# Earlier placement of the list-building matmuls of the top-k selection inside the shared MLP's steps

A Trainium2 kernel in raw Bass, reviewed for correctness before it was run.

## The reference

~~~python
import numpy as np
import jax
import jax.numpy as jnp
def _softmax(x, axis=-1):
    return jax.nn.softmax(x, axis=axis)
def _gelu(x):
    return jax.nn.gelu(x, approximate=True)
def _silu(x):
    return jax.nn.silu(x)
def _sigmoid(x):
    return jax.nn.sigmoid(x)
def _layernorm(x, axis=-1, eps=1e-05):
    m = jnp.mean(x, axis=axis, keepdims=True)
    v = jnp.var(x, axis=axis, keepdims=True)
    return (x - m) / jnp.sqrt(v + eps)
def _scatter_add(tgt, idx, src, axis=0):
    return tgt.at[idx].add(src)
def _segment_sum(src, seg, n):
    return jax.ops.segment_sum(src, seg, n)
kernel_name = 'mk_sandwich_d1_jaxref_r4_12094c'
def setup_inputs(seed: int=0):
    np.random.seed(seed)
    _w = jnp.asarray
    def _L0_attn_setup():
        import jax, jax.numpy as jnp
        import numpy as np
        N_HEAD = 16
        HEAD_SIZE = 256
        EMBED = 256
        MULTI_HEAD_SIZE = HEAD_SIZE // N_HEAD
        B, S = (4, 512)
        key = jax.random.key(seed)
        k1, k2, k3, k4 = jax.random.split(key, 4)
        x = jax.random.normal(k1, (B, S, EMBED), dtype=jnp.float32)
        w_qkv = jax.random.normal(k2, (3 * HEAD_SIZE, EMBED), dtype=jnp.float32) * 0.02
        w_proj = jax.random.normal(k3, (EMBED, HEAD_SIZE), dtype=jnp.float32) * 0.02
        b_proj = jax.random.normal(k4, (EMBED,), dtype=jnp.float32) * 0.02
        return {'x': x, 'w_qkv': w_qkv, 'w_proj': w_proj, 'b_proj': b_proj}
    _L0_attn_in = _L0_attn_setup()
    def _L0_ffn_setup():
        import jax, jax.numpy as jnp
        import numpy as np
        E = 16
        F_C = 2.0
        D = 256
        I = 4 * D
        IS = 2 * D
        B, S = (4, 256)
        key = jax.random.key(seed)
        ks = jax.random.split(key, 8)
        w = 0.02
        return {'hidden_states': jax.random.normal(ks[0], (B, S, D), dtype=jnp.float32), 'gate_w': jax.random.normal(ks[1], (E, D), dtype=jnp.float32) * w, 'Wg': jax.random.normal(ks[2], (E, I, D), dtype=jnp.float32) * w, 'Wu': jax.random.normal(ks[3], (E, I, D), dtype=jnp.float32) * w, 'Wd': jax.random.normal(ks[4], (E, D, I), dtype=jnp.float32) * w, 'Sg': jax.random.normal(ks[5], (IS, D), dtype=jnp.float32) * w, 'Su': jax.random.normal(ks[6], (IS, D), dtype=jnp.float32) * w, 'Sd': jax.random.normal(ks[7], (D, IS), dtype=jnp.float32) * w}
    _L0_ffn_in = _L0_ffn_setup()
    _d = {'L0_attn_x': _L0_attn_in['x'], 'L0_attn_w_qkv': _L0_attn_in['w_qkv'], 'L0_attn_w_proj': _L0_attn_in['w_proj'], 'L0_attn_b_proj': _L0_attn_in['b_proj'], 'L0_ffn_gate_w': _L0_ffn_in['gate_w'], 'L0_ffn_Wg': _L0_ffn_in['Wg'], 'L0_ffn_Wu': _L0_ffn_in['Wu'], 'L0_ffn_Wd': _L0_ffn_in['Wd'], 'L0_ffn_Sg': _L0_ffn_in['Sg'], 'L0_ffn_Su': _L0_ffn_in['Su'], 'L0_ffn_Sd': _L0_ffn_in['Sd']}
    _x0 = _d['L0_attn_x']
    _d['L0_attn_x'] = jax.random.normal(jax.random.fold_in(jax.random.key(seed), 1), (8, 1024, 256), dtype=_x0.dtype)
    del _x0
    return _d
def reference(L0_attn_x, L0_attn_w_qkv, L0_attn_w_proj, L0_attn_b_proj, L0_ffn_gate_w, L0_ffn_Wg, L0_ffn_Wu, L0_ffn_Wd, L0_ffn_Sg, L0_ffn_Su, L0_ffn_Sd):
    def _L0_attn_ref(x, w_qkv, w_proj, b_proj):
        import jax, jax.numpy as jnp
        import numpy as np
        N_HEAD = 16
        HEAD_SIZE = 256
        EMBED = 256
        MULTI_HEAD_SIZE = HEAD_SIZE // N_HEAD
        B, S = (4, 512)
        qkv = jnp.einsum('bse,he->bsh', x, w_qkv)
        q, k, v = jnp.split(qkv, 3, axis=-1)
        scale = 1.0 / np.sqrt(MULTI_HEAD_SIZE).astype(np.float32)
        scores = jnp.einsum('bqh,bkh->bqk', q, k) * scale
        probs = jax.nn.softmax(scores, axis=-1)
        out = jnp.einsum('bqk,bkh->bqh', probs, v)
        Bn, Sn, H = out.shape
        out = jnp.swapaxes(out, 1, 2).reshape(Bn, Sn, H)
        out = jnp.einsum('bsh,eh->bse', out, w_proj) + b_proj
        return out
    def _L0_ffn_ref(hidden_states, gate_w, Wg, Wu, Wd, Sg, Su, Sd):
        import jax, jax.numpy as jnp
        import numpy as np
        E = 16
        F_C = 2.0
        D = 256
        I = 4 * D
        IS = 2 * D
        B, S = (4, 256)
        b, s, d = hidden_states.shape
        T = b * s
        C = int(T * F_C / E)
        flat_x = hidden_states.reshape(T, d)
        logits = flat_x @ gate_w.T
        scores = jax.nn.softmax(logits, axis=-1).T
        topk_weight, topk_idx = jax.lax.top_k(scores, C)
        xg = flat_x[topk_idx]
        g = jnp.einsum('ecd,eid->eci', xg, Wg)
        u = jnp.einsum('ecd,eid->eci', xg, Wu)
        h = jax.nn.gelu(g, approximate=False) * u
        eo = jnp.einsum('eci,edi->ecd', h, Wd)
        eo = eo * topk_weight[..., None]
        flat_out = jnp.zeros_like(flat_x).at[topk_idx.reshape(-1)].add(eo.reshape(-1, d))
        out = flat_out.reshape(b, s, d)
        sg = hidden_states @ Sg.T
        su = hidden_states @ Su.T
        shared = jax.nn.gelu(sg, approximate=False) * su @ Sd.T
        return out + shared
    x = L0_attn_x
    x = x + _layernorm(_L0_attn_ref(_layernorm(x, axis=-1), L0_attn_w_qkv, L0_attn_w_proj, L0_attn_b_proj), axis=-1)
    x = x + _layernorm(_L0_ffn_ref(_layernorm(x, axis=-1), L0_ffn_gate_w, L0_ffn_Wg, L0_ffn_Wu, L0_ffn_Wd, L0_ffn_Sg, L0_ffn_Su, L0_ffn_Sd), axis=-1)
    return x
_drawn_inputs = setup_inputs
def setup_inputs(seed=0):
    import zlib
    import numpy as np
    out = dict(_drawn_inputs(seed))
    spreads = {}
    factors = {}
    for name, (base, spread) in spreads.items():
        noise = np.random.default_rng([zlib.crc32(name.encode()), seed]).standard_normal(out[name].shape)
        drawn = base * np.exp(spread * noise) if base else spread * noise
        out[name] = jnp.asarray(drawn.astype(out[name].dtype))
    for name, factor in factors.items():
        out[name] = (out[name] * factor).astype(out[name].dtype)
    return out
~~~

## The kernel before

This version passed the check below.

Parts that the change does not touch are left out, as marked.

~~~python
import numpy as np
from contextlib import ExitStack
import concourse.bass as bass
from concourse import mybir
F32 = mybir.dt.float32
F32R = mybir.dt.float32r
BF16 = mybir.dt.bfloat16
I32 = mybir.dt.int32
ALU = mybir.AluOpType
ACT = mybir.ActivationFunctionType
AX = mybir.AxisListType
NB, S, D = 8, 1024, 256
T = NB * S
P = 128
E = 16
CAP = 2 * T // E
I_EXP, I_SH = 4 * D, 2 * D
KD = D // P
NT = S // P
NU = T // 512
ROW = D + E
EPS = 1e-5
XS = 4
GROUPS, GE = 4, 4
# ... lines 25 to 50 left out
def setup(nc, io, c):
    with ExitStack() as ctx:
        sb = lambda n, s, d=F32: ctx.enter_context(nc.sbuf_tensor(n, s, d))
        raw = {n: sb("raw_" + n, [P, KD, D]) for n in ("wq", "wk", "wv", "wp")}
        mf = sb("mf", [P, KD, D])
        ps = ctx.enter_context(nc.psum_tensor("ps_m", [P, KD, 512], F32))
        sem = lambda n: ctx.enter_context(nc.semaphore(n))
# ... lines 58 to 98 left out
def attention(nc, io, c):
    with ExitStack() as ctx:
        sb = lambda n, s, d=F32: ctx.enter_context(nc.sbuf_tensor(n, s, d))
        pair = lambda n, s: (sb(n + "_hi", s, F32R), sb(n + "_lo", s, F32R))
        X = sb("X", [P, XS, NT, D])
# ... lines 104 to 106 left out
        V = pair("V", [P, NT, D])
        Pr = sb("Pr", [P, 2, S])
        PT = pair("PT", [P, 2, NT, P])
        O = pair("O", [P, NT, D])
        Y = sb("Y", [P, NT, D])
        XNB = sb("XNB", [P, NT, ROW])
        xn2T = sb("xn2T", [P, KD, S])
        LT = sb("LT", [E, S])
# ... lines 115 to 121 left out
        psS = ctx.enter_context(nc.psum_tensor("psS", [P, 4, 512], F32))
        psPT = ctx.enter_context(nc.psum_tensor("psPT", [P, S], F32))
        psO = ctx.enter_context(nc.psum_tensor("psO", [P, 512], F32))
        psL = ctx.enter_context(nc.psum_tensor("psL", [P, 512], F32))
        sem = lambda n: ctx.enter_context(nc.semaphore(n))
# ... lines 127 to 363 left out
                elif R.post:
                    for f in (norm_y, norm_x1):
                        for h in range(2):
                            f(r, h)
            rounds(a, body)
        def stats(v, src, n, part):
            if part < 2:
                for t in range(4 * part, 4 * part + 4):
                    i = v.bn_stats(st[n][:, t, :], src(t))
                return i
            if part == 2:
                v.drain()
                for t in range(NT):
                    v.bn_aggr(mv[n][:, t, :], st[n][:, t, :])
                v.drain()
            return layernorm_scale(v, part - 2, mv[n], ve[:, :], rs[n][:, :], shift[n][:, :], tmp[:, :], NT)
        @blk.vector
        def _(v):
            v.wait_ge(s_x, 16)
            for part in range(4):
                i = stats(v, lambda t: X[:, 0, t, :], 0, part)
            i.then_inc(s_r1, 1)
            def body(R):
                r = R.r
                if R.attn:
                    for k in range(4):
                        dk, ht = k % 2, k // 2
                        wait(v, s_xh, 4 * r + k + 1)
                        hi = xnT[0][:, dk, ht * 512:(ht + 1) * 512].rearrange("d (p j) -> d j p", j=4)
                        lo = xnT[1][:, dk, ht * 512:(ht + 1) * 512].rearrange("d (p j) -> d j p", j=4)
                        v.tensor_tensor(lo, psS[:, k, :].rearrange("d (j p) -> d j p", j=4), hi.bitcast(F32),
                                        ALU.subtract).then_inc(s_xl, 1)
                if R.post:
                    for k in range(4):
                        hm, jp = k // 2, k % 2
                        wait(v, s_y, 4 * (r - 1) + k + 1)
                        t = 4 * hm + 2 * jp
                        v.tensor_tensor(Y[:, t:t + 2, :], psS[:, k, :].rearrange("p (t c) -> p t c", t=2),
                                        c.bias[:, :].unsqueeze(1).to_broadcast([P, 2, D]), ALU.add).then_inc(s_yb, 1)
                if R.attn:
                    for k in range(4):
                        m, h = k % 2, k // 2
                        wait(v, s_th, 4 * r + k + 1)
                        v.tensor_tensor(tT[1][:, m, h * 512:(h + 1) * 512], psS[:, k, :],
                                        tT[0][:, m, h * 512:(h + 1) * 512].bitcast(F32), ALU.subtract).then_inc(s_tl, 1)
                    for k in range(4):
                        wait(v, s_vh, 4 * r + k + 1)
                        v.tensor_tensor(V[1][:, 2 * k:2 * k + 2, :], psS[:, k, :].rearrange("p (t c) -> p t c", t=2),
                                        V[0][:, 2 * k:2 * k + 2, :].bitcast(F32), ALU.subtract).then_inc(s_vl, 1)
                def gate_shift():
                    wait(v, s_lg, r - 1)
                    lg = psL[:, 0:NT * E].rearrange("p (t e) -> p t e", t=NT)
                    v.tensor_reduce(gmax[:, :], lg, AX.X, ALU.max)
                    v.drain()
                    v.tensor_tensor(SM[:, :, :], lg, gmax[:, :].unsqueeze(2).to_broadcast([P, NT, E]),
                                    ALU.subtract).then_inc(s_sm, 1)
                def gate_scores():
                    wait(v, s_sme, r - 1)
                    v.tensor_reduce(gsum[:, :], SM[:, :, :], AX.X, ALU.add)
                    v.drain()
                    v.reciprocal(gsum[:, :], gsum[:, :])
                    v.drain()
                    v.tensor_tensor(XNB[:, :, D:ROW], SM[:, :, :], gsum[:, :].unsqueeze(2).to_broadcast([P, NT, E]), ALU.mult)
                    v.drain()
                    v.tensor_copy(c.SC[:, :, bass.ds(2 * (r - 2), 2), :].rearrange("p j h e -> p h j e"),
                                  XNB[:, :, D:ROW].rearrange("p (h j) e -> p h j e", h=2)).then_inc(s_sc, 1)
                def ln_next(part):
                    if part == 0:
                        wait(v, s_x, 16 * (r + 2))
                    i = stats(v, lambda t: X[:, (r + 1) % XS, t, :], 0, part)
                    if part == 3:
                        i.then_inc(s_r1, 1)
                def ln_y(part):
                    if part == 0:
                        v.drain()
                    i = stats(v, lambda t: Y[:, t, :], 1, part)
                    if part == 3:
                        i.then_inc(s_ry, 1)
                def ln_x1(part):
                    if part < 2:
                        wait(v, s_x1, 2 * (r - 1) + part + 1)
                    i = stats(v, lambda t: X[:, (r - 1) % XS, t, :], 2, part)
                    if part == 3:
                        i.then_inc(s_r2, 1)
                tasks = {}
                if R.post:
                    tasks |= {(0, 1): (ln_y, 0), (1, 0): (ln_y, 1), (2, 0): (ln_y, 2), (2, 1): (ln_y, 3),
                              (6, 0): (ln_x1, 0), (6, 1): (ln_x1, 1), (7, 0): (ln_x1, 2), (7, 1): (ln_x1, 3)}
                if R.ln_next:
                    tasks |= {(3, 0): (ln_next, 0), (3, 1): (ln_next, 1), (4, 0): (ln_next, 2), (4, 1): (ln_next, 3)}
                def task(step, side):
                    if (step, side) in tasks:
                        f, part = tasks[step, side]
                        f(part)
                if R.gate:
                    gate_shift()
                for step in range(NT + 3 if R.attn else 0):
                    i0, i1, i3 = step, step - 1, step - 3
                    if i3 >= 0:
                        wait(v, s_oh, 8 * r + i3 + 1)
                        v.scalar_tensor_tensor(O[1][:, i3, :], psO[:, 0:D], rinv[:, i3:i3 + 1], O[0][:, i3, :].bitcast(F32),
                                               ALU.mult, ALU.subtract).then_inc(s_ol, 1)
                    if i0 < NT:
                        wait(v, s_s, 8 * r + i0 + 1)
                        b = 2 * (i0 % 2)
                        v.tensor_reduce(negmax[:, i0:i0 + 1], psS[:, b:b + 2, :].rearrange("p a c -> p (a c)"), AX.X, ALU.max,
                                        negate=True).then_inc(s_max, 1)
                    task(step, 0)
                    if 0 <= i1 < NT:
                        wait(v, s_exp, 8 * r + i1 + 1)
                        v.reciprocal(rinv[:, i1:i1 + 1], rowsum[:, i1:i1 + 1]).then_inc(s_ri, 1)
                        for h in range(2):
                            wait(v, s_pth, 2 * (8 * r + i1) + h + 1)
                            v.tensor_tensor(PT[1][:, i1 % 2, 4 * h:4 * h + 4, :],
                                            psPT[:, h * 512:(h + 1) * 512].rearrange("p (t c) -> p t c", t=4),
                                            PT[0][:, i1 % 2, 4 * h:4 * h + 4, :].bitcast(F32), ALU.subtract).then_inc(s_ptl, 1)
                    task(step, 1)
                    if step == 1 and R.gate:
                        gate_scores()
                if not R.attn:
                    if R.gate:
                        gate_scores()
                    if R.post:
                        for part in range(4):
                            ln_y(part)
                        for part in range(4):
                            ln_x1(part)
            rounds(v, body)
        @blk.gpsimd
        def _(g):
            def add_x(r):
                for h in range(2):
                    wait(g, s_yn, 2 * (r - 1) + h + 1)
                    x = X[:, (r - 1) % XS, 4 * h:4 * h + 4, :]
                    g.tensor_tensor(x, x, Y[:, 4 * h:4 * h + 4, :], ALU.add).then_inc(s_x1, 1)
            def body(R):
                r = R.r
                if R.post:
                    add_x(r)
            rounds(g, body)
SL = 32
NG = NU * E
SC_N = 4 * NG
CW = SC_N // GROUPS // 2
NBIT = 30
class TopK:
    FIRST_COUNT = 3
    MASKS = FIRST_COUNT + 31
    CHUNKS = MASKS + 7
    def __init__(self, nc, io, c, sb, sem, ps):
        self.io, self.c, self.ps = io, c, ps
        self.SCT = sb("SCT", [P, SC_N])
        self.junk = sb("junk", [P, SC_N], BF16)
        self.cnt = sb("cnt", [P, 1])
        self.off, self.cand, self.BT = sb("off", [P, 1], I32), sb("cand", [P, 1], I32), sb("BT", [P, NBIT + 4], I32)
        self.same = sb("same", [P, P])
        self.mcol, self.mrow = sb("mcol", [P, P], I32), sb("mrow", [P, 1], I32)
        self.mcolf, self.mrowf = sb("mcolf", [P, P]), sb("mrowf", [P, 1])
        self.ones, self.incl, self.strict, self.identb = (sb(n, [P, P], BF16) for n in ("ones", "incl", "strict", "identb"))
        self.MT = sb("MT", [P, 2, SC_N], BF16)
        self.MK = sb("MK", [P, 4, 2, NG], BF16)
        self.RK = sb("RK", [P, 4, 2, NG])
        self.tot = [sb(f"tot{n}", [P, 2, NU, E]) for n in range(2)]
        self.PRE = sb("PRE", [P, 2, NG])
        self.digit = sb("digit", [P, SC_N], I32)
        self.LO, self.HI = (sb(n, [P, GROUPS, SC_N // GROUPS], BF16) for n in ("LO", "HI"))
        self.TV, self.TVi = sb("TV", [P, SC_N // GROUPS], BF16), sb("TVi", [P, SC_N // GROUPS], I32)
        self.pcol_i, self.pcol = sb("pcol_i", [P, 1], I32), sb("pcol", [P, 1])
        self.VI = sb("VI", [P, SL, CW], BF16)
        self.lo1 = sb("lo1", [P, 2, CW // GE, SL, GE], BF16)
        self.hi1 = sb("hi1", [P, SL, CW], BF16)
        self.val = sb("val", [P, 2, 2, SL, CW], BF16)
        self.vi, self.vu, self.vj = (sb(n, [P, 2, GE * SL], I32) for n in ("vi", "vu", "vj"))
        self.LS = sb("LS", [P, GROUPS, GE, SL], I32)
        self.s_const, self.s_sct, self.s_scv = sem("s_const"), sem("s_sct"), sem("s_scv")
        self.s_cnt, self.s_sum = sem("s_cnt"), sem("s_sum")
        self.s_mask, self.s_mt, self.s_mk = sem("s_mask"), sem("s_mt"), sem("s_mk")
        self.s_tot, self.s_totc, self.s_rank, self.s_rkc = sem("s_tot"), sem("s_totc"), sem("s_rank"), sem("s_rkc")
        self.s_dig, self.s_digc = sem("s_dig"), sem("s_digc")
        self.s_lo1, self.s_hi1 = sem("s_lo1"), sem("s_hi1")
        self.s_val, self.s_val_pool = sem("s_val"), sem("s_val_pool")
        self.s_mul, self.s_dec, self.s_ls = sem("s_lmul"), sem("s_dec"), sem("s_ls")
        self.s_lst = sem("s_lst")
        H = SL // 2
        M = self.MASKS
        self.vec = {2: [self.v_const], M: [self.v_masks], M + 2: [self.v_prefix], M + 3: [self.v_ahead],
                    M + 4: [self.v_rank], M + 5: [self.v_slot], M + 6: [self.v_slot2, self.v_digits]}
        self.act = {1: [self.a_sct], M + 1: [self.a_mk], M + 2: [self.a_tot, lambda a: self.a_rank(a, (0,))],
                    M + 3: [lambda a: self.a_rank(a, (1, 2))], M + 3.5: [lambda a: self.a_rank(a, (3,))],
                    M + 6: [self.a_digits]}
        self.pe = {1: [self.p_sct], M + 1: [self.p_masks], M + 2: [self.p_tot, lambda e: self.p_rank(e, (0,))],
                   M + 3: [lambda e: self.p_rank(e, (1, 2))], M + 3.5: [lambda e: self.p_rank(e, (3,))]}
        put = lambda table, step, f: table.setdefault(step, []).append(f)
        places = [x for s in range(self.CHUNKS, 4 * self.CHUNKS) for x in [s] + [s + 0.5] * (4 if s % 4 == 1 else 0)]
        later = lambda place, n: sorted(set(x for x in places if x > place))[n - 1]
        for k in range(2 * GROUPS):
            at = lambda piece: places[5 * k + piece]
            for h in range(2):
                put(self.vec, at(h), lambda v, k=k, h=h: self.v_lo1(v, k, h))
                put(self.vec, at(2 + h), lambda v, k=k, h=h: self.v_hi1(v, k, h))
                put(self.pe, later(at(4), 2 + h), lambda e, k=k, h=h: self.p_lists(e, k, h))
            put(self.vec, at(4), lambda v, k=k: self.v_val(v, k))
            if k % 2:
                put(self.act, later(at(4), 4), lambda a, k=k: self.a_dec(a, k // 2))
                put(self.vec, later(at(4), 4), lambda v, k=k: self.v_dec(v, k // 2))
    def run(self, table, eng, step, rest=False):
        for s in sorted(table):
            if (s > step) if rest else (s == step):
                for f in table[s]:
                    f(eng)
    def pool(self, g):
        g.iota(self.mcol[:, :], [[1, P]], base=0, channel_multiplier=0)
        g.iota(self.mrow[:, :], [[0, 1]], base=0, channel_multiplier=1)
        g.iota(self.pcol_i[:, :], [[0, 1]], base=0, channel_multiplier=1)
        g.iota(self.TVi[:, :], [[NU, 4], [1, NU], [0, GE]], base=0, channel_multiplier=0)
        g.memset(self.ones[:, :], 1.0)
        for i in range(NBIT + 4):
            g.memset(self.BT[:, i:i + 1], 1 << (NBIT - 1 - i) if i < NBIT else 0)
        for v in range(SL):
            g.memset(self.VI[:, v, :], float(v))
        g.drain().then_inc(self.s_const, 1)
        for k in range(2 * GROUPS):
            if k >= 2:
                g.wait_ge(self.s_mul, 2 * (k - 1))
            g.wait_ge(self.s_hi1, 2 * k + 2)
            g.tensor_tensor(self.val[:, k % 2, 1, SL // 2:SL, :], self.hi1[:, SL // 2:SL, :], self.tile_numbers(k, SL // 2),
                            ALU.mult).then_inc(self.s_val_pool, 1)
    def cols(self, k):
        return k // 2, slice(k % 2 * CW, (k % 2 + 1) * CW)
    def tile_numbers(self, k, n):
        return self.TV[:, self.cols(k)[1]].unsqueeze(1).to_broadcast([P, n, CW])
    def count(self, v, i):
        v.tensor_scalar(self.junk[:, :], self.SCT[:, :], self.cand[:, 0:1].bitcast(F32), 0.0, ALU.is_ge, ALU.add,
                        accum_out=self.cnt[:, 0:1]).then_inc(self.s_cnt, 1)
    def sum(self, pe, i):
        wait(pe, self.s_cnt, i + 1)
        pe.matmul(self.ps[:, 0, 0:1], self.same[:, :], self.cnt[:, 0:1], start=True, stop=True).then_inc(self.s_sum, 1)
    def update(self, v, i):
        wait(v, self.s_sum, i + 1)
        v.scalar_tensor_tensor(self.off[:, :], self.ps[:, 0, 0:1], float(CAP), self.BT[:, bass.ds(i, 1)], ALU.is_lt, ALU.mult)
        v.drain()
        v.scalar_tensor_tensor(self.cand[:, :], self.cand[:, :], self.BT[:, bass.ds(i + 1, 1)], self.off[:, :],
                               ALU.bitwise_or, ALU.bitwise_xor)
        v.drain()
    def vec_step(self, v, s):
        first, n = self.FIRST_COUNT, self.MASKS
        if not isinstance(s, int):
            self.update(v, s - first - 1)
            self.count(v, s - first)
            return
        if first < s < n:
            self.update(v, s - first - 1)
        if first <= s < n:
            self.count(v, s - first)
        self.run(self.vec, v, s)
    def pe_middle(self, pe, s):
        if not isinstance(s, int) or self.FIRST_COUNT < s - 1 < self.MASKS:
            self.sum(pe, s - self.FIRST_COUNT - 2)
    def pe_step(self, pe, s):
        if isinstance(s, int):
            self.run(self.pe, pe, s)
    def act_step(self, a, s):
        if isinstance(s, int):
            self.run(self.act, a, s)
    def p_sct(self, pe):
        for h in range(2):
            for j in range(4):
                i = pe.transpose(self.ps[:, h, j * P:(j + 1) * P], self.c.SC[:, j, 8 * h:8 * h + 8, :].rearrange("p u e -> p (u e)"),
                                 self.c.ident[:, :])
        i.then_inc(self.s_sct, 1)
    def a_sct(self, a):
        a.wait_ge(self.s_sct, 1)
        a.activation(self.SCT[:, :], self.ps[:, :, :].rearrange("p h c -> p (h c)"), ACT.Copy).then_inc(self.s_scv, 1)
    def v_const(self, v):
        v.wait_ge(self.s_const, 1)
        v.tensor_copy(self.mcolf[:, :], self.mcol[:, :])
        v.tensor_copy(self.mrowf[:, :], self.mrow[:, :])
        v.tensor_copy(self.pcol[:, :], self.pcol_i[:, :])
        v.tensor_copy(self.TV[:, :], self.TVi[:, :])
        v.tensor_copy(self.identb[:, :], self.c.ident[:, :])
        v.tensor_copy(self.cand[:, :], self.BT[:, 0:1])
        v.drain()
        v.tensor_scalar(self.incl[:, :], self.mcolf[:, :], self.mrowf[:, 0:1], None, ALU.is_ge)
        v.tensor_scalar(self.strict[:, :], self.mcolf[:, :], self.mrowf[:, 0:1], None, ALU.is_gt)
        v.tensor_scalar(self.mcol[:, :], self.mcol[:, :], E - 1, None, ALU.bitwise_and)
        v.tensor_scalar(self.mrow[:, :], self.mrow[:, :], E - 1, None, ALU.bitwise_and)
        v.drain()
        v.tensor_copy(self.mcolf[:, :], self.mcol[:, :])
        v.tensor_copy(self.mrowf[:, :], self.mrow[:, :])
        v.drain()
        v.tensor_scalar(self.same[:, :], self.mcolf[:, :], self.mrowf[:, 0:1], None, ALU.is_equal)
        v.wait_ge(self.s_scv, 1)
        v.drain()
    def v_masks(self, v):
        thr = self.cand[:, 0:1].bitcast(F32)
        v.tensor_scalar(self.MT[:, 0, :], self.SCT[:, :], thr, None, ALU.is_gt)
        v.tensor_scalar(self.MT[:, 1, :], self.SCT[:, :], thr, None, ALU.is_equal).then_inc(self.s_mask, 1)
    def p_masks(self, pe):
        pe.wait_ge(self.s_mask, 1)
        for k in range(2):
            out = self.ps[:, k, :].bitcast(BF16)
            for t in range(8):
                i = pe.transpose(out[:, t * P:(t + 1) * P], self.MT[:, k, t * P:(t + 1) * P], self.identb[:, :])
        i.then_inc(self.s_mt, 1)
    def a_mk(self, a):
        a.wait_ge(self.s_mt, 1)
        for k in range(2):
            for h in range(2):
                i = a.activation(self.MK[:, :, k, h * P:(h + 1) * P],
                                 self.ps[:, k, :].bitcast(BF16)[:, h * 512:(h + 1) * 512].rearrange("p (j q) -> p j q", j=4), ACT.Copy)
        i.then_inc(self.s_mk, 1)
    def mk(self, j):
        return self.MK[:, j, :, :].rearrange("p k n -> p (k n)")
    def p_tot(self, pe):
        pe.wait_ge(self.s_mk, 1)
        for j in range(4):
            i = pe.matmul(self.ps[:, 0, :], self.ones[:, :], self.mk(j), start=(j == 0), stop=(j == 3))
        i.then_inc(self.s_tot, 1)
    def a_tot(self, a):
        a.wait_ge(self.s_tot, 1)
        a.activation(self.tot[0][:, :, :, :].rearrange("p k u e -> p (k u e)"), self.ps[:, 0, :], ACT.Copy).then_inc(self.s_totc, 1)
    def p_rank(self, pe, js):
        for j in js:
            pe.wait_ge(self.s_totc, 1)
            if j >= 1:
                wait(pe, self.s_rkc, j - 1)
            for jj in range(4):
                i = pe.matmul(self.ps[:, (j + 1) % 2, :], (self.incl if jj < j else self.strict)[:, :], self.mk(jj),
                              start=(jj == 0), stop=(jj == 3))
            i.then_inc(self.s_rank, 1)
    def a_rank(self, a, js):
        for j in js:
            a.wait_ge(self.s_rank, j + 1)
            a.activation(self.RK[:, j, :, :].rearrange("p k n -> p (k n)"), self.ps[:, (j + 1) % 2, :], ACT.Copy).then_inc(self.s_rkc, 1)
    def v_prefix(self, v):
        v.wait_ge(self.s_totc, 1)
        cur, step = 0, 1
        while step < NU:
            a, b = self.tot[cur], self.tot[1 - cur]
            v.tensor_copy(b[:, :, 0:step, :], a[:, :, 0:step, :])
            v.tensor_tensor(b[:, :, step:NU, :], a[:, :, step:NU, :], a[:, :, 0:NU - step, :], ALU.add)
            v.drain()
            cur, step = 1 - cur, 2 * step
        self.inc = self.tot[cur]
    def v_ahead(self, v):
        pre, inc = self.PRE[:, :, :].rearrange("p k (u e) -> p k u e", e=E), self.inc
        v.memset(pre[:, :, 0:1, :], 0.0)
        v.tensor_copy(pre[:, :, 1:NU, :], inc[:, :, 0:NU - 1, :])
        v.drain()
        v.tensor_tensor(pre[:, 1, :, :], pre[:, 1, :, :], inc[:, 0, NU - 1:NU, :].to_broadcast([P, NU, E]), ALU.add)
        v.drain()
    def v_rank(self, v):
        v.wait_ge(self.s_rkc, 4)
        v.tensor_tensor(self.RK[:, :, :, :].rearrange("p j k n -> p j (k n)"), self.RK[:, :, :, :].rearrange("p j k n -> p j (k n)"),
                        self.PRE[:, :, :].rearrange("p k n -> p (k n)").unsqueeze(1).to_broadcast([P, 4, 2 * NG]), ALU.add)
        v.drain()
    def v_slot(self, v):
        for k in range(2):
            v.scalar_tensor_tensor(self.RK[:, :, k, :], self.RK[:, :, k, :], -4096.0, self.MK[:, :, k, :], ALU.add, ALU.mult)
        v.drain()
    def v_slot2(self, v):
        v.tensor_tensor(self.RK[:, :, 0, :], self.RK[:, :, 0, :], self.RK[:, :, 1, :], ALU.add)
        v.drain()
        v.tensor_scalar(self.SCT[:, :].bitcast(I32).rearrange("p (j n) -> p j n", j=4), self.RK[:, :, 0, :], 4096.0, None, ALU.add)
        v.drain()
    def v_digits(self, v):
        slot = self.SCT[:, :].bitcast(I32)
        v.tensor_scalar(self.digit[:, :], slot, 5, None, ALU.logical_shift_right)
        v.drain()
        v.tensor_scalar(slot, slot, SL - 1, None, ALU.bitwise_and).then_inc(self.s_dig, 1)
    def a_digits(self, a):
        a.wait_ge(self.s_dig, 1)
        for dst, src in ((self.LO, self.SCT[:, :].bitcast(I32)), (self.HI, self.digit[:, :])):
            i = a.activation(dst[:, :, :].rearrange("p g (t e) -> p g t e", e=GE),
                             src.rearrange("p (t g e) -> p g t e", g=GROUPS, e=GE), ACT.Copy).then_inc(self.s_digc, 1)
    def one_hot(self, v, out, digits, k, h):
        g, cols = self.cols(k)
        a, n = h * SL // 2, SL // 2
        return v.tensor_tensor(out[:, a:a + n, :], digits[:, g, cols].unsqueeze(1).to_broadcast([P, n, CW]),
                               self.VI[:, a:a + n, :], ALU.is_equal)
    def v_lo1(self, v, k, h):
        if h == 0:
            v.wait_ge(self.s_digc, 2)
            wait(v, self.s_mul, 2 * (k - 1))
        g, cols = self.cols(k)
        a, n = h * SL // 2, SL // 2
        split = lambda x: x.rearrange("p v (t e) -> p v t e", e=GE)
        v.tensor_tensor(self.lo1[:, k % 2, :, a:a + n, :].rearrange("p t v e -> p v t e"),
                        split(self.LO[:, g, cols].unsqueeze(1).to_broadcast([P, n, CW])),
                        split(self.VI[:, a:a + n, :]), ALU.is_equal).then_inc(self.s_lo1, 1)
    def v_hi1(self, v, k, h):
        if h == 0 and k:
            v.wait_ge(self.s_val, k)
            v.wait_ge(self.s_val_pool, k)
        self.one_hot(v, self.hi1, self.HI, k, h).then_inc(self.s_hi1, 1)
    def v_val(self, v, k):
        v.wait_ge(self.s_hi1, 2 * k + 2)
        wait(v, self.s_mul, 2 * (k - 1))
        v.tensor_scalar(self.val[:, k % 2, 0, :, :], self.hi1[:, :, :], self.pcol[:, 0:1], None, ALU.mult)
        v.tensor_tensor(self.val[:, k % 2, 1, 0:SL // 2, :], self.hi1[:, 0:SL // 2, :], self.tile_numbers(k, SL // 2),
                        ALU.mult).then_inc(self.s_val, 1)
    def p_lists(self, pe, k, h):
        g = k // 2
        if h == 0:
# ... lines 768 to 801 left out
def mlp(nc, io, c, shared):
    NI = (I_SH if shared else I_EXP) // P
    N = NB if shared else E
    W_N = 1 if shared else 2
    SLOTS = NI + 2
    with ExitStack() as ctx:
        tag = "sh_" if shared else "ex_"
        sb = lambda n, s, d=F32: ctx.enter_context(nc.sbuf_tensor(tag + n, s, d))
# ... lines 810 to 813 left out
        XT = [pair(f"XT{i}", [P, KD, 512]) for i in range(2)]
        GL, HF = sb("GL", [P, 2, 512]), sb("HF", [P, 2, 512])
        H = pair("H", [P, SLOTS, 512])
        OUT = sb("OUT", [P, 8, D])
        lists = None
        psG = ctx.enter_context(nc.psum_tensor(tag + "psG", [P, 2, 512], F32))
        psU = ctx.enter_context(nc.psum_tensor(tag + "psU", [P, 2, 512], F32))
        psX = ctx.enter_context(nc.psum_tensor(tag + "psXT", [P, 2, 512], F32))
        psD = ctx.enter_context(nc.psum_tensor(tag + "psD", [P, 2, 512], F32))
        sem = lambda n: ctx.enter_context(nc.semaphore(tag + n))
# ... lines 824 to 830 left out
        if shared:
            XR = sb("XR", [P, 2, KD, 512])
# ... lines 833 to 837 left out
        else:
            raw = {w: sb("raw_" + w, [P, NI * D])[:, :] for w in "gud"}
            XG = [sb(f"XG{i}", [P, 8, ROW]) for i in range(2)]
            GI = [sb(f"GI{i}", [P, 8], I32) for i in range(2)]
            TW = [sb(f"TW{i}", [P, 8]) for i in range(2)]
# ... lines 843 to 983 left out
        XAT = (1, 2) if shared else (3, 4)
# ... lines 985 to 1158 left out
def output(nc, io, c):
    with ExitStack() as ctx:
        sb = lambda n, s, d=F32: ctx.enter_context(nc.sbuf_tensor(n, s, d))
        NBUF = 4
        F = [sb(f"F{i}", [P, NT, D]) for i in range(NBUF)]
# ... lines 1164 to 1167 left out
        sem = lambda n: ctx.enter_context(nc.semaphore(n))
# ... lines 1169 to 1225 left out
def build(nc, io, phases="abcde", taps=None):
    with ExitStack() as ctx:
        c = Consts()
        sb = lambda n, s, d=F32: ctx.enter_context(nc.sbuf_tensor(n, s, d))
# ... lines 1230 to 1232 left out
        with ExitStack() as inner:
            sa = lambda n, s, d=F32: inner.enter_context(nc.sbuf_tensor(n, s, d))
# ... lines 1235 to 1258 left out
def kernel(**inputs):
# ... lines 1260 to 1263 left out
    io = {n[:-3]: nc.dram_tensor(n, v.shape, mybir.dt.from_np(v.dtype), kind="ExternalInput").ap() for n, v in arrays.items()}
    io["out"] = nc.dram_tensor("out_dram", (T, D), F32, kind="ExternalOutput").ap()
    for n, shape, dt in (("XN", (T, ROW), F32), ("X1", (T, D), F32), ("XN2T", (NB, P, KD, S), F32), ("ACC", (T, D), F32),
                         ("LIST", (E, CAP), I32)):
        io[n] = nc.dram_tensor(n, shape, dt).ap()
# ... lines 1269 to 1272 left out
~~~

## The change

The top-k code spreads its work over the steps of the shared MLP. This version issues each half chunk of the TensorE matmuls that build the token lists one place sooner: the first and second distinct place after the chunk's operands are scheduled, instead of the second and third. A cap at `places[5 * (k + 2)]` keeps them no later than the place where VectorE starts refilling the same operand buffers for chunk k+2. The products and their semaphores stay the same; the operand buffers are freed sooner.

~~~diff
--- before.py
+++ after.py
@@ -560,9 +560,9 @@
             at = lambda piece: places[5 * k + piece]
             for h in range(2):
                 put(self.vec, at(h), lambda v, k=k, h=h: self.v_lo1(v, k, h))
                 put(self.vec, at(2 + h), lambda v, k=k, h=h: self.v_hi1(v, k, h))
-                put(self.pe, later(at(4), 2 + h), lambda e, k=k, h=h: self.p_lists(e, k, h))
+                put(self.pe, min(later(at(4), 1 + h), places[5 * (k + 2)]), lambda e, k=k, h=h: self.p_lists(e, k, h))
             put(self.vec, at(4), lambda v, k=k: self.v_val(v, k))
             if k % 2:
                 put(self.act, later(at(4), 4), lambda a, k=k: self.a_dec(a, k // 2))
                 put(self.vec, later(at(4), 4), lambda v, k=k: self.v_dec(v, k // 2))
~~~

## The check

The check is the build for the chip, then a run in the instruction-level simulator with its race detector on. The run must end, and the outputs must be finite and agree with the reference within bounds. The ways it can end:

A. it passes
B. a data race: two accesses to the same memory (SBUF, PSUM or DRAM) that nothing orders, a PSUM bank conflict among them
C. a semaphore race: a wait that different increments can meet, or an increment or clear that is not ordered with a wait and can change what the wait sees
D. deadlock or hang: instructions wait on each other for ever, whether the build finds the cycle, the simulator stops, or the run times out
E. NaN or inf turns up in an output or on the way
F. wrong values: finite, but they differ from the reference by more than the check allows
G. a read of memory that was never written or still holds another tile's data, or an access out of bounds
H. the build refuses the kernel: no space, an operand or instruction that the hardware rules do not allow, or a check of the builder such as low-precision accumulation
I. the chip stops the program with an error

## The review, before the run

**What moves.** `CHUNKS` is 41. `places` repeats with a period of 8 entries: 41, four times 41.5, 42, 43, 44, then 45 and so on. `v_val` for k=0..7 sits at `places[5k+4]`: 41.5, 45.5, 47, 49.5, 53, 54, 57.5, 60.

| k | PE places before | PE places after | cap |
|---|---|---|---|
| 0 | 43, 44 | 42, 43 | 45.5 |
| 1 | 47, 48 | 46, 47 | 48 |
| 2 | 49, 49.5 | 48, 49 | 49.5 |
| 3 | 51, 52 | 50, 51 | 53.5 |
| 4 | 54, 55 | 53.5, 54 | 55 |
| 5 | 56, 57 | 55, 56 | 57.5 |
| 6 | 59, 60 | 58, 59 | 61 |
| 7 | 61.5, 62 | 61, 61.5 | 62 |

The cap never binds. The largest index, 45, is well inside `places`. The order (k,0), (k,1), (k+1,0) stays strictly increasing, so accumulation order and the start and stop flags are unchanged.

**Operand buffers.** `lo1[:, k % 2]` and `val[:, k % 2]` are refilled after `wait(v, self.s_mul, 2 * (k - 1))`, and in the pool after `g.wait_ge(self.s_mul, 2 * (k - 1))`. Two increments per k from TensorE alone meet these exactly. Earlier matmuls only satisfy them sooner. `hi1` is ordered by `s_val` and `s_val_pool`, and TensorE takes no part in it.

**Producer before consumer.** Every PE place is still strictly later than the chunk's `v_val`. The old order on the chip could not rest on place distance alone, since the engines run independently. `s_lo1`, `s_val` and `s_val_pool` must therefore carry it, and their counts do not change. GpSimd's half may finish after TensorE arrives; that is a stall, because the pool depends only on `s_hi1` and on `s_mul` from chunk k-2.

**Deadlock.** This is the main risk: TensorE now blocks closer behind VectorE.
- PE s+1 waiting on vector s occurs for 47→48, 54→55 and 60→61. The passing code already does this: `p_masks` at M+1 waits for `v_masks` at M.
- 41.5→42, 45.5→46, 49.5→50 and 57.5→58: the vector's half place follows step 4m+1. Its MLP inputs should have been issued before PE enters the next integer place.
- 53→53.5 is the tightest. It is safe if PE's half place follows the gate and up matmuls of step 53. The four vector pieces at 4m+1.5 suggest that the down projection follows those matmuls. `p_rank(3)` at M+3.5 already waits there for ACT's `a_rank(1)` at M+3.
- The old code let the vector at 49.5 wait for PE at 49.5. The new schedule relaxes that to PE 49.

**PSUM.** `ps` has two banks. Group 1 now starts at PE 48, while `a_dec(0)` is at ACT 49; before, both were at 49. With one bank per group parity this is harmless: group 2 starts at 53.5, long after `a_dec(0)`, and group 3 at 58, after `a_dec(1)` at 53. If both groups shared one bank behind an `s_dec` wait, PE 48 would wait for ACT 49 and could lock up. The two-bank shape, the `(j + 1) % 2` habit in `p_rank` and `g = k // 2` at the top of `p_lists` favour alternation. The Trainium skill's "PSUM — Partial Sum Buffer" page limits what a starting matmul clears to its own bank and the quadrants it writes, so an open group in the other bank is unharmed.

**Decode.** `a_dec` stays at 49, 53, 57.5 and 63, and all its matmuls now come earlier still. `v_dec` is unchanged.

**Numerics, shapes, space.** No tile, dtype or access pattern changes. PE's last place falls from 62 to 61.5, so nothing falls off the end.

**Least trust:** the bank choice and the `s_dec` wait in `p_lists` at k=2, then 53→53.5. Both would show as a hang.

A 82%, B 3%, C 1%, D 10%, E 0.5%, F 2%, G 0.5%, H 0.5%, I 0.5%

Forecast: A

## The result

The version passed the check.

## An earlier try

An earlier version of this change deadlocked:

~~~text
DeadlockException: Deadlock detected!
simulate(): machine quiescent with 5 timeline(s) still parked — deadlock:
  core 0 I-8837: parked on SemWait { wait: SyncWait { sync_type: semaphore, id: 191, ant_name: Some("sh_s_ls"), wait_mode: sem_ge_imm, wait_value: Some(4), wait_reg: None }, receive_overhead_ns: 8 }
  core 0 I-8850: parked on SemWait { wait: SyncWait { sync_type: semaphore, id: 97, ant_name: Some("barrier_Pool_Activation_PE_DVE_SP_release"), wait_mode: sem_ge_imm, wait_value: Some(1), wait_reg: None }, receive_overhead_ns: 4 }
  core 0 I-8852: parked on SemWait { wait: SyncWait { sync_type: semaphore, id: 97, ant_name: Some("barrier_Pool_Activation_PE_DVE_SP_release"), wait_mode: sem_ge_imm, wait_value: Some(1), wait_reg: None }, receive_overhead_ns: 12 }
  core 0 I-8854: parked on SemWait { wait: SyncWait { sync_type: semaphore, id: 97, ant_name: Some("barrier_Pool_Activation_PE_DVE_SP_release"), wait_mode: sem_ge_imm, wait_value: Some(1), wait_reg: None }, receive_overhead_ns: 11 }
[cut]
~~~

From that version to this one:

~~~diff
--- before.py
+++ after.py
@@ -503,19 +503,19 @@
             rounds(g, body)
 SL = 32
 NG = NU * E
 SC_N = 4 * NG
 CW = SC_N // GROUPS // 2
 NBIT = 30
 class TopK:
     FIRST_COUNT = 3
     MASKS = FIRST_COUNT + 31
-    CHUNKS = MASKS + 8
+    CHUNKS = MASKS + 7
     def __init__(self, nc, io, c, sb, sem, ps):
         self.io, self.c, self.ps = io, c, ps
         self.SCT = sb("SCT", [P, SC_N])
         self.junk = sb("junk", [P, SC_N], BF16)
         self.cnt = sb("cnt", [P, 1])
         self.off, self.cand, self.BT = sb("off", [P, 1], I32), sb("cand", [P, 1], I32), sb("BT", [P, NBIT + 4], I32)
         self.same = sb("same", [P, P])
         self.mcol, self.mrow = sb("mcol", [P, P], I32), sb("mrow", [P, 1], I32)
         self.mcolf, self.mrowf = sb("mcolf", [P, P]), sb("mrowf", [P, 1])
@@ -544,30 +544,30 @@
         self.s_val, self.s_val_pool = sem("s_val"), sem("s_val_pool")
         self.s_mul, self.s_dec, self.s_ls = sem("s_lmul"), sem("s_dec"), sem("s_ls")
         self.s_lst = sem("s_lst")
         H = SL // 2
         M = self.MASKS
         self.vec = {2: [self.v_const], M: [self.v_masks], M + 2: [self.v_prefix], M + 3: [self.v_ahead],
                     M + 4: [self.v_rank], M + 5: [self.v_slot], M + 6: [self.v_slot2, self.v_digits]}
         self.act = {1: [self.a_sct], M + 1: [self.a_mk], M + 2: [self.a_tot, lambda a: self.a_rank(a, (0,))],
                     M + 3: [lambda a: self.a_rank(a, (1, 2))], M + 3.5: [lambda a: self.a_rank(a, (3,))],
-                    M + 7: [self.a_digits]}
+                    M + 6: [self.a_digits]}
         self.pe = {1: [self.p_sct], M + 1: [self.p_masks], M + 2: [self.p_tot, lambda e: self.p_rank(e, (0,))],
                    M + 3: [lambda e: self.p_rank(e, (1, 2))], M + 3.5: [lambda e: self.p_rank(e, (3,))]}
         put = lambda table, step, f: table.setdefault(step, []).append(f)
         places = [x for s in range(self.CHUNKS, 4 * self.CHUNKS) for x in [s] + [s + 0.5] * (4 if s % 4 == 1 else 0)]
         later = lambda place, n: sorted(set(x for x in places if x > place))[n - 1]
         for k in range(2 * GROUPS):
             at = lambda piece: places[5 * k + piece]
             for h in range(2):
                 put(self.vec, at(h), lambda v, k=k, h=h: self.v_lo1(v, k, h))
                 put(self.vec, at(2 + h), lambda v, k=k, h=h: self.v_hi1(v, k, h))
-                put(self.pe, later(at(4), 2 + h), lambda e, k=k, h=h: self.p_lists(e, k, h))
+                put(self.pe, min(later(at(4), 1 + h), places[5 * (k + 2)]), lambda e, k=k, h=h: self.p_lists(e, k, h))
             put(self.vec, at(4), lambda v, k=k: self.v_val(v, k))
             if k % 2:
                 put(self.act, later(at(4), 4), lambda a, k=k: self.a_dec(a, k // 2))
                 put(self.vec, later(at(4), 4), lambda v, k=k: self.v_dec(v, k // 2))
     def run(self, table, eng, step, rest=False):
         for s in sorted(table):
             if (s > step) if rest else (s == step):
                 for f in table[s]:
                     f(eng)
~~~

## Why

The change moves only TensorE table entries, and every move is earlier. Four things could have broken it: the issue order against the other engines, the reuse of operand buffers, the use of the PSUM banks, and the end of the table.

**The end of the table.** The earlier try decides this point. Its diff to this version has `CHUNKS = MASKS + 8`, `a_digits` at `M + 7` and the old TensorE line. The kernel before, which passed, is printed with that same TensorE line but with `MASKS + 7` and `M + 6`. The two therefore differ in the start place and the place of `a_digits`, not in the line this change edits.

With `CHUNKS` at 42, chunk 7's `v_val` lies at 61.5, its matmuls at 63 and 64, and `a_dec` and `v_dec` for group 3 at `later(61.5, 4)`, which is 65. With 41, `v_val` lies at 60 and the last decode at 63. T/512 units of `I_SH // P` steps make 16 × 4 = 64 steps, 0 to 63, and the half places at `s % 4 == 1` fit four steps per unit. On that count, places 64 and 65 are never visited, unless a line left out calls `run` with `rest=True`, which runs every entry after a given step.

The report agrees. One timeline waits for `sh_s_ls` to reach 4, one per group by `GROUPS`, and the three others shown are at the release of a barrier over all five engines, by their higher instruction numbers the closing one. That points to an increment never issued rather than a ring of waits. The waiter's line and the body of `v_dec` are left out, and the fifth timeline is cut. So the waiter cannot be placed in code order; the holder, the last `v_dec`, would come after the last step.

This version keeps the decode at 63 and brings TensorE's last place from 62 to 61.5. On the count of 64 steps, place 63 leaves no slack. The new TensorE line with 42 (not run) would leave the decode at 65.

**Refill of `lo1` and `val`.** VectorE waits with `wait(v, self.s_mul, 2 * (k - 1))`, and GpSimd with `g.wait_ge(self.s_mul, 2 * (k - 1))`. In the kernel before, the refills of chunks 3, 4 and 6 at 48, 49.5 and 55 waited for second halves of chunks 1, 2 and 4 in the same place. Those halves now sit at 47, 49 and 54. The cap `places[5 * (k + 2)]` binds for no k.

**Operands ready.** `later` takes only `x > place`, so each matmul stays behind its chunk's `v_val`. The tightest step is 53 to 53.5. Half places for TensorE are not new: the passing kernel had `p_lists` at 49.5 and `p_rank` at `M + 3.5`. A slip by one more, `later(at(4), h)`, would take index −1 for h = 0, which is place 163. The cap would then bind and put the first half of chunk 0 at 45.5, after its second half at 42 (not run).

**PSUM.** Group 1's first matmul is now at 48, one step before `a_dec(0)` at 49; before, both were at 49. One shared bank behind a wait on that read could have locked up. The lines that choose the bank are left out. The pass shows that no cycle and no conflict arose, but not which line prevents it.

The step loop of `mlp` is left out as well. That TensorE's half place follows the matmuls VectorE needs in that step rests on the pass.

## On a chip

The pass says nothing of whether the earlier matmuls save time on a chip; no timing is shown. The Trainium skill's "PSUM — Partial Sum Buffer" page says that two engines in one bank and quadrant at once raise an error and mostly corrupt the reader's data, so the bank choice in the lines left out matters there too.

## The review in hindsight

The forecast was right. The table of places decided it: it showed that each matmul moves earlier, stays behind its `v_val`, and loosens the same-place waits at 48, 49.5 and 55, of which the review named only the one at 49.5.

There is one real gap. "PE's last place falls from 62 to 61.5, so nothing falls off the end" looks at TensorE alone. The entry nearest the end is the last `a_dec` and `v_dec` at 63, which the review lists as unchanged but never sets against a step count. If the loop left out runs T/512 × `I_SH // P` = 64 steps, 63 is the last one. The earlier try's numbers point to exactly this margin. The answer still held, because the change does not move the decode.

The review also relied on half places for TensorE without noting that the printed `pe_step` runs its table only under `if isinstance(s, int)`. The old entry at 49.5 in the passing kernel shows that lines left out run such places.

The 10% for a hang went to waits between engines. The recorded deadlock reads instead as an increment that was never issued.

## What to carry to other kernels

When work is hung on a table of step numbers, work out the last entry of every engine and compare it with the number of steps that run. Here a start later by one moved the final decode from 63 to 65, and that version deadlocked.
In a deadlock report, look at where the other engines stand. If they are at the closing barrier while one waits for a count, look for an increment that was never issued before looking for a ring of waits.
